# A change to a kernel

A Trainium2 kernel in raw Bass. Each change is traced through the code before it is run; then its result is given, and at the end why.

## The inputs

From the reference program:

~~~python
kernel_name = 'mk_prb_d1_jaxref_r4_92fa31'
~~~

The reference program's inputs, by name, type and shape:

~~~text
L0_attn_x: float32 [2, 1024, 512]
L0_attn_Wq: float32 [512, 512]
L0_attn_Wk: float32 [512, 512]
L0_attn_Wv: float32 [512, 512]
L0_attn_Wo: float32 [512, 512]
L0_ffn_router_weight: float32 [8, 512]
L0_ffn_e_score_correction_bias: float32 [8]
L0_ffn_gate_w: float32 [8, 352, 512]
L0_ffn_up_w: float32 [8, 352, 512]
L0_ffn_down_w: float32 [8, 512, 352]
L0_ffn_shared_gate_w: float32 [704, 512]
L0_ffn_shared_up_w: float32 [704, 512]
L0_ffn_shared_down_w: float32 [512, 704]
~~~

## The kernel

This version passes the check below. Parts that the changes do not touch are left out, as marked.

~~~python
import concourse.bass as bass
from concourse import mybir
from contextlib import ExitStack
F32 = mybir.dt.float32
F32R = mybir.dt.float32r
BF16 = mybir.dt.bfloat16
I32 = mybir.dt.int32
ALU = mybir.AluOpType
ACT = mybir.ActivationFunctionType
AX = mybir.AxisListType
B, S, D = 2, 1024, 512
T = B * S
H, DK = 16, 32
P = 128
NT = T // P
KC = D // P
TBW = 512
NTB = T // TBW
E, F = 8, 352
NSH = 2
NST = (2 * T + E * (P - 1)) // P
NSLOT = NST * P
FCH = [(0, 128), (128, 128), (256, 96)]
# ... lines 24 to 27 left out
def wait(eng, sem, value):
    if not (isinstance(value, int) and value <= 0):
        eng.wait_ge(sem, value)
def pipeline(eng, count, unroll, stages, back=0):
    deepest = max(lag for lag, _ in stages)
    first = max(1, -(-(deepest + back) // unroll))
    last = count // unroll
    def step(i, c):
        for lag, stage in stages:
            turn, at = divmod(c - lag, unroll)
            if isinstance(i, int):
                if 0 <= unroll * (i + turn) + at < count:
                    stage(i + turn, at)
            else:
                stage(i + turn, at)
    for i in range(min(first, last)):
        for c in range(unroll):
            step(i, c)
    if last > first:
        with eng.Fori(first, last) as i:
            for c in range(unroll):
                step(i, c)
    for c in range(count - unroll * last + deepest):
        step(last + c // unroll, c % unroll)
def moe_attention_kernel(nc, x, wqk, wv, wo, router, bias, gate, up, down, sgate, sup, sdown, out):
    qk_hi = nc.dram_tensor("qk_hi", [2 * D, T], F32, kind="Internal").ap()
    qk_lo = nc.dram_tensor("qk_lo", [2 * D, T], F32, kind="Internal").ap()
    v_dram = nc.dram_tensor("v_rows", [P, NT, H, 2 * DK], F32, kind="Internal").ap()
    row_dram = nc.dram_tensor("max_rows", [2 * H, S], F32, kind="Internal").ap()
    xn_dram = nc.dram_tensor("xn_rows", [T + P, D], F32, kind="Internal").ap()
    slots_dram = nc.dram_tensor("slots", [NSLOT, 2], F32, kind="Internal").ap()
    with ExitStack() as ctx:
        ident = ctx.enter_context(nc.sbuf_tensor("ident", [P, P], F32))
        slot_of = ctx.enter_context(nc.sbuf_tensor("slot_of", [P, NT, 2], I32))
        entry = ctx.enter_context(nc.sbuf_tensor("entry", [P, NT, 2, 2], F32))
        slot_table = ctx.enter_context(nc.sbuf_tensor("slot_table", [P, NST, 2], F32))
        expert_of = ctx.enter_context(nc.sbuf_tensor("expert_of", [P, NST], I32))
        with nc.sbuf_tensor("xt_hi", [P, KC, T], F32R) as xt_hi, \
                nc.sbuf_tensor("xt_lo", [P, KC, T], F32R) as xt_lo:
            norm_phase(nc, x, wv, xt_hi, xt_lo, ident, v_dram, xn_dram, out)
# ... lines 68 to 78 stand in the diff
            attend_phase(nc, ident, qk_hi, qk_lo, v_dram, row_dram, gate, up, g_sb, u_sb, attended)
            with nc.sbuf_tensor("d_sb", [P, E * len(FCH), D], F32) as d_sb:
                out_phase(nc, wo, down, ident, attended, d_sb, out)
                routed_phase(nc, ident, g_sb, u_sb, d_sb, slot_table, expert_of, xn_dram, attended,
                             out)
def allocator(nc, ctx):
    def sbuf(name, shape, dt=F32):
        return ctx.enter_context(nc.sbuf_tensor(name, shape, dt))
    def psum(name, shape):
        return ctx.enter_context(nc.psum_tensor(name, shape, F32))
# ... lines 89 to 94 stand in the diff
        U = 4
        x_tile = sbuf("x_tile", [P, U, D])
        stats = sbuf("stats", [P, U, 6])
        moments = sbuf("moments", [P, U, 2])
# ... lines 99 to 101 left out
        xn = sbuf("xn", [P, U, D])
        zeros = sbuf("zeros", [P, D])
        tile_hi = sbuf("tile_hi", [P, U, KC, P], F32R)
        tile_lo = sbuf("tile_lo", [P, U, KC, P], F32R)
        wv_raw = sbuf("wv_raw", [P, KC, D])
        wv_hi = sbuf("wv_hi", [P, KC, D], F32R)
        wv_lo = sbuf("wv_lo", [P, KC, D], F32R)
        v_stage = sbuf("v_stage", [P, U, H, 2 * DK], F32R)
        ps_t = [psum(f"ps_t{n}", [P, KC, P]) for n in range(U)]
        ps_v = [psum(f"ps_v{n}", [P, D]) for n in range(U)]
        x_loaded = [sem(f"x_loaded{n}") for n in range(U)]
# ... lines 113 to 134 left out
        zeros_ready = sem("zeros_ready")
        zeros_stored = sem("zeros_stored")
        with nc.Block() as block:
            @block.sync
            def _(sp):
                def load(i, c):
                    t = U * i + c
                    if isinstance(i, int) and i == 0 and c == U - 1:
                        sp.dma_start(wv_raw[:, :, :], wv).then_inc(wv_loaded, 16)
                    wait(sp, xn_ready, t - U + 1)
                    sp.dma_start(x_tile[:, c, :], x[bass.ds(t * P, P), :]).then_inc(x_loaded[c], 16)
                def store_xn(i, c):
                    t = U * i + c
                    wait(sp, xn_ready, t + 1)
                    sp.dma_start(xn_dram[bass.ds(t * P, P), :], xn[:, c, :]).then_inc(xn_stored[c], 16)
                def store_v(i, c):
                    t = U * i + c
# ... lines 152 to 161 stand in the diff
                    sp.wait_ge(v_stored[n], 16 * (NT // U))
            @block.gpsimd
            def _(pool):
                nc.gpsimd.memset(ident[:, :], 0.0).then_inc(ident_zeroed, 1)
# ... lines 166 to 170 left out
            def _(dve):
                def normalize(i, c):
                    t = U * i + c
                    wait(dve, x_loaded[c], 16 * (i + 1))
# ... lines 175 to 179 left out
                    nc.vector.tensor_scalar(var_eps[:, c:c + 1], moments[:, c, 1:2], EPS, None,
                                            ALU.add).then_inc(var_ready, 1)
                def scale(i, c):
# ... lines 183 to 188 left out
                    nc.vector.tensor_scalar(xn[:, c, :], x_tile[:, c, :], moments[:, c, 0:1],
                                            rstd[:, c:c + 1], ALU.subtract,
                                            ALU.mult).then_inc(xn_ready, 1)
                def lo(i, c):
# ... lines 193 to 196 left out
                    nc.vector.tensor_tensor(tile_lo[:, c], ps_t[c][:, :, :], tile_hi[:, c].bitcast(F32),
                                            ALU.subtract).then_inc(lo_ready, 1)
                def save_lo(i, c):
                    t = U * i + c
                    wait(dve, lo_ready, t + 1)
                    nc.vector.tensor_copy(xt_lo[:, :, bass.ds(t * P, P)], tile_lo[:, c]
                                          ).then_inc(lo_saved, 1)
                def v_lo(i, c):
# ... lines 205 to 207 left out
                    nc.vector.tensor_tensor(v[:, :, DK:], ps_v[c][:, :].rearrange("p (h d) -> p h d", h=H),
                                            v[:, :, 0:DK].bitcast(F32),
                                            ALU.subtract).then_inc(v_lo_ready, 1)
                nc.vector.memset(zeros[:, :], 0.0).then_inc(zeros_ready, 1)
                def split_wv(i, c):
                    if isinstance(i, int) and i == 0 and c == 0:
                        dve.wait_ge(wv_hi_ready, 1)
                        nc.vector.tensor_tensor(wv_lo[:, :, :], wv_raw[:, :, :],
                                                wv_hi[:, :, :].bitcast(F32),
                                                ALU.subtract).then_inc(wv_lo_ready, 1)
                pipeline(dve, NT, U, [(0, normalize), (0, scale), (1, lo), (1, split_wv), (1, save_lo),
                                      (3, v_lo)])
            @block.scalar
            def _(act):
                def split_wv(i, c):
                    if isinstance(i, int) and i == 0 and c == 0:
                        act.wait_ge(wv_loaded, 16)
                        nc.scalar.activation(wv_hi[:, :, :], wv_raw[:, :, :],
                                             ACT.Copy).then_inc(wv_hi_ready, 1)
# ... lines 227 to 231 left out
                def hi(i, c):
# ... lines 233 to 236 left out
                    nc.scalar.activation(tile_hi[:, c], ps_t[c][:, :, :], ACT.Copy).then_inc(hi_ready, 1)
                def save_hi(i, c):
                    t = U * i + c
                    wait(act, hi_ready, t + 1)
                    nc.scalar.activation(xt_hi[:, :, bass.ds(t * P, P)], tile_hi[:, c],
                                         ACT.Copy).then_inc(hi_saved, 1)
                def v_hi(i, c):
# ... lines 244 to 246 left out
                    nc.scalar.activation(v_stage[:, c, :, 0:DK],
                                         ps_v[c][:, :].rearrange("p (h d) -> p h d", h=H),
                                         ACT.Copy).then_inc(v_hi_ready, 1)
                pipeline(act, NT, U, [(0, root), (1, hi), (1, split_wv), (1, save_hi), (3, v_hi)])
            @block.tensor
            def _(pe):
# ... lines 253 to 271 left out
                    last.then_inc(v_done, 1)
                def first_multiply(i, c):
                    if isinstance(i, int) and i == 0 and c == 0:
                        pe.wait_ge(wv_lo_ready, 1)
# ... lines 276 to 282 stand in the diff
        CH = 2 * D // P
        w_raw = sbuf("w_raw", [P, U, KC, P])
        w_hi = sbuf("w_hi", [P, U, KC, P], F32R)
        w_lo = sbuf("w_lo", [P, U, KC, P], F32R)
        stage_hi = sbuf("stage_hi", [P, U, T], F32R)
        stage_lo = sbuf("stage_lo", [P, U, T], F32R)
# ... lines 289 to 295 stand in the diff
        G = E // 2
        group = sbuf("group", [P, NT, G])
        beats = sbuf("beats", [P, NT, E])
        rank = sbuf("rank", [P, NT, E])
# ... lines 300 to 304 left out
        ps_q = [psum(f"ps_q{n}", [P, TBW]) for n in range(NTB)]
# ... lines 306 to 310 left out
        stored = [sem(f"stored{n}") for n in range(U)]
# ... lines 312 to 319 left out
        w_hi_ready = sem("w_hi_ready")
        w_lo_ready = sem("w_lo_ready")
        q_done = sem("q_done")
        q_hi_ready = sem("q_hi_ready")
# ... lines 324 to 329 stand in the diff
        ranks_done = sem("ranks_done")
        with nc.Block() as block:
            @block.sync
            def _(sp):
                sp.dma_start(r_raw[:, :, :], router).then_inc(r_loaded, 16)
                sp.dma_start(bias_b[:, 0, :], bias.rearrange("(a e) -> a e", a=1).broadcast_to([P, E])).then_inc(bias_loaded, 16)
                def load(i, c):
                    t = U * i + c
                    wait(sp, w_lo_ready, t - U + 1)
                    sp.dma_start(w_raw[:, c], wqk[bass.ds(t, 1)].rearrange("a p k m -> (a p) k m")
                                 ).then_inc(w_loaded[c], 16)
                def store(i, c):
                    t = U * i + c
# ... lines 343 to 349 stand in the diff
            def _(act):
                act.wait_ge(r_loaded, 16)
                nc.scalar.activation(r_hi[:, :, :], r_raw[:, :, :], ACT.Copy).then_inc(r_hi_ready, 1)
                for n in range(NTB):
                    act.wait_ge(logits_done, n + 1)
                    nc.scalar.activation(logits_t[:, n * TBW:(n + 1) * TBW], ps_r[0:E, :],
                                         ACT.Copy).then_inc(logits_copied, 1)
                act.wait_ge(logits_turned, 1)
                nc.scalar.activation(score[:, :, :], ps_s[:, :, :], ACT.Sigmoid).then_inc(score_ready, 1)
                def split(i, c):
                    t = U * i + c
                    wait(act, w_loaded[c], 16 * (i + 1))
                    wait(act, q_done, NTB * (t - U + 1))
                    nc.scalar.activation(w_hi[:, c], w_raw[:, c], ACT.Copy).then_inc(w_hi_ready, 1)
                def evacuate(i, c):
                    t = U * i + c
                    wait(act, stored[c], 32 * i)
                    for n in range(NTB):
                        wait(act, q_done, NTB * t + n + 1)
                        nc.scalar.activation(stage_hi[:, c, n * TBW:(n + 1) * TBW], ps_q[n][:, :],
                                             ACT.Copy).then_inc(q_hi_ready, 1)
                pipeline(act, CH, U, [(0, split), (1, evacuate)])
            @block.tensor
            def _(pe):
                pe.wait_ge(r_lo_ready, 1)
                for n in range(NTB):
                    pe.wait_ge(logits_copied, n) if n else None
                    j = 0
                    for k in range(KC):
                        for a, b in ((r_hi, xt_hi), (r_lo, xt_hi), (r_hi, xt_lo)):
# ... lines 380 to 384 left out
                pe.wait_ge(logits_copied, NTB)
                for t in range(NT):
                    last = nc.tensor.transpose(ps_s[:, t, :], logits_t[:, t * P:(t + 1) * P],
                                               ident[0:E, 0:E])
                last.then_inc(logits_turned, 1)
                def multiply(i, c):
                    t = U * i + c
                    wait(pe, w_lo_ready, t + 1)
                    for n in range(NTB):
                        wait(pe, q_lo_ready, NTB * (t - 1) + n + 1)
                        j = 0
                        for k in range(KC):
                            for a, b in ((w_hi, xt_hi), (w_lo, xt_hi), (w_hi, xt_lo)):
# ... lines 398 to 402 left out
                pipeline(pe, CH, U, [(0, multiply)])
# ... lines 404 to 417 left out
            def _(pool):
# ... lines 419 to 428 left out
                def top2(value, n, flag):
                    then(nc.gpsimd.memset(rank[:, :, 0:n], 0.0))
                    for e in range(n):
                        then(nc.gpsimd.tensor_tensor(
                            lead[:, :, 0:n], value[:, :, e:e + 1].broadcast_to([P, NT, n]),
                            value[:, :, 0:n], ALU.subtract))
# ... lines 435 to 439 left out
                        then(nc.gpsimd.tensor_tensor(rank[:, :, 0:n], rank[:, :, 0:n],
                                                     beats[:, :, 0:n], ALU.add))
# ... lines 442 to 444 left out
                then(nc.gpsimd.tensor_tensor(biased[:, :, :], score[:, :, :],
                                             bias_b[:, :, :].broadcast_to([P, NT, E]), ALU.add))
                pairs = biased[:, :, :].rearrange("p t (g j) -> p t g j", j=2)
                then(nc.gpsimd.tensor_tensor(group[:, :, :], pairs[:, :, :, 0], pairs[:, :, :, 1],
                                             ALU.add))
                top2(group, G, group[:, :, :])
                for j in range(2):
                    then(nc.gpsimd.tensor_tensor(pairs[:, :, :, j], pairs[:, :, :, j],
# ... lines 453 to 458 stand in the diff
                nc.vector.tensor_tensor(r_lo[:, :, :], r_raw[:, :, :], r_hi[:, :, :].bitcast(F32),
                                        ALU.subtract).then_inc(r_lo_ready, 1)
                def split(i, c):
                    t = U * i + c
                    wait(dve, w_hi_ready, t + 1)
                    nc.vector.tensor_tensor(w_lo[:, c], w_raw[:, c], w_hi[:, c].bitcast(F32),
                                            ALU.subtract).then_inc(w_lo_ready, 1)
                def evacuate(i, c):
                    t = U * i + c
                    for n in range(NTB):
                        cols = slice(n * TBW, (n + 1) * TBW)
                        wait(dve, q_hi_ready, NTB * t + n + 1)
                        nc.vector.tensor_tensor(stage_lo[:, c, cols], ps_q[n][:, :],
                                                stage_hi[:, c, cols].bitcast(F32),
                                                ALU.subtract).then_inc(q_lo_ready, 1)
                pipeline(dve, CH, U, [(0, split), (1, evacuate)])
# ... lines 475 to 480 left out
                then(nc.vector.tensor_tensor(weight[:, :, :], chosen[:, :, :], score[:, :, :],
                                             ALU.mult))
                then(nc.vector.reduce_sum(total[:, :], weight[:, :, :], AX.X))
                then(nc.vector.tensor_scalar(total[:, :], total[:, :], 1e-20, None, ALU.add))
                then(nc.vector.reciprocal(total[:, :], total[:, :]))
                then(nc.vector.tensor_scalar(total[:, :], total[:, :], ROUTE_SCALE, None, ALU.mult))
                then(nc.vector.tensor_tensor(
                    weight[:, :, :], weight[:, :, :],
                    total[:, :].rearrange("p (t a) -> p t a", a=1).broadcast_to([P, NT, E]), ALU.mult))
                dve.wait_ge(ranks_done, 1)
                then(nc.vector.tensor_copy(earlier_of[:, :, :], ps_rank[:, :, :]))
                then(nc.vector.tensor_copy(count_of[:, :, :], ps_count[:, :, :]))
def attend_phase(nc, ident, q_hi, q_lo, v_dram, row_dram, gate, up, g_sb, u_sb, attended):
    HS = 4
    NB = 12
    U = HS * NB
# ... lines 497 to 516 left out
    assert all(BLOCKS[n][1] == 0 for n in STARTS) and ENDS[1] == NB - 1
    ROWS_BEFORE = {n: (n + TURN - ROW - ROW_LATER) // NB + 1 for n in ENDS}
    TURNS_BEFORE = sum((ROW - n - TURN - 1 + ROW_LATER) // NB + 1 for n in ENDS)
    DIAGONAL = [n for n, (qb, kt) in enumerate(BLOCKS) if kt >= 4 * qb]
# ... lines 521 to 526 left out
    with ExitStack() as ctx:
        sbuf, psum, sem = allocator(nc, ctx)
# ... lines 529 to 581 left out
        with nc.Block() as block:
            @block.sync
            def _(sp):
                def load_head(i, c):
# ... lines 586 to 588 left out
                    for n, (q_src, k_src) in enumerate(((q_hi, q_hi), (q_hi, q_lo), (q_lo, q_hi))):
                        rows = slice(n * DK, (n + 1) * DK)
# ... lines 591 to 609 left out
            def _(pool):
# ... lines 611 to 619 left out
                def lo(i, c):
# ... lines 621 to 625 left out
                    nc.gpsimd.tensor_tensor(prob_lo[:, c % NP, 0:w], prob[:, c % NP, 0:w],
                                            prob_hi[:, c % NP, 0:w].bitcast(F32),
                                            ALU.subtract).then_inc(lo_pool, 1)
                pipeline(pool, STEPS, U, [(0, lo)])
            @block.scalar
            def _(act):
# ... lines 632 to 643 left out
                def load_row(i, c):
# ... lines 645 to 648 left out
                    act.dma_start(qs[ROWS:ROWS + 1, c // NB, :].bitcast(F32),
                                  row_dram[bass.ds(g, 1), :]).then_inc(row_loaded[c // NB], 16)
# ... lines 651 to 658 left out
                def hi(i, c):
# ... lines 660 to 665 left out
                    nc.scalar.activation(prob_hi[:, c % NP, 0:w], prob[:, c % NP, 0:w],
                                         ACT.Copy).then_inc(hi_act, 1)
                def copy_o(i, c):
# ... lines 669 to 675 left out
                    nc.scalar.activation(o_copy[:, half, :], ps_o[half][0:VW, :],
                                         ACT.Copy).then_inc(o_copied, 1)
# ... lines 678 to 680 left out
            def _(dve):
# ... lines 682 to 697 left out
                def lo(i, c):
# ... lines 699 to 703 left out
                    nc.vector.tensor_tensor(prob_lo[:, c % NP, 0:w], prob[:, c % NP, 0:w],
                                            prob_hi[:, c % NP, 0:w].bitcast(F32),
                                            ALU.subtract).then_inc(lo_dve, 1)
                def hi(i, c):
# ... lines 708 to 715 left out
                def normalize(i, c):
# ... lines 717 to 727 left out
                    nc.vector.tensor_tensor(o_sum[:, :, :], ps_ot[:, :, 0:DK], o_part[:, :, :],
                                            ALU.add).then_inc(sum_ready, 1)
# ... lines 730 to 737 left out
                pipeline(dve, STEPS, U, [(LO, lo), (HI, hi), (NORM, normalize), (0, maximum)])
            @block.tensor
            def _(pe):
# ... lines 741 to 800 left out
                def turn_o(i, c):
# ... lines 802 to 808 left out
                    rows = HS * i + c // NB + ROWS_BEFORE[n]
                    wait(pe, row_ready, min(rows, B * H) if isinstance(rows, int) else rows)
# ... lines 811 to 814 left out
                pipeline(pe, STEPS, U, [(AHEAD, score), (0, maximum), (VALUE, value), (TURN, turn_o),
                                        (ROW, turn_row)])
def out_phase(nc, wo, down, ident, attended, d_sb, out):
    with ExitStack() as ctx:
# ... lines 819 to 825 stand in the diff
        a_tile = work[:, U:2 * U, :]
        y_tile = sbuf("y_tile", [P, U, D])
        a_hi = sbuf("a_hi", [P, U, KC, P], F32R)
        a_lo = sbuf("a_lo", [P, U, KC, P], F32R)
        ps_t = [psum(f"ps_at{n}", [P, KC, P]) for n in range(U)]
# ... lines 831 to 837 stand in the diff
        tile_ready = sem("a_tile_ready")
        turned = sem("a_turned")
        hi_ready = sem("a_hi_ready")
        lo_ready = sem("a_lo_ready")
        y_done = sem("a_y_done")
        added = sem("a_added")
# ... lines 844 to 858 stand in the diff
                    sp.dma_start(x_tile[:, c, :], out[bass.ds(t * P, P), :]).then_inc(x_loaded[c], 16)
                def store(i, c):
# ... lines 861 to 880 stand in the diff
                    t = U * i + c
                    wait(dve, turned, t - U + 1)
                    nc.vector.tensor_copy(a_tile[:, c, :], attended[:, bass.ds(t, 1), :]
                                          .rearrange("p a d -> p (a d)")).then_inc(tile_ready, 1)
                def lo(i, c):
                    t = U * i + c
                    wait(dve, hi_ready, t + 1)
                    nc.vector.tensor_tensor(a_lo[:, c], ps_t[c][:, :, :], a_hi[:, c].bitcast(F32),
                                            ALU.subtract).then_inc(lo_ready, 1)
                def add(i, c):
                    t = U * i + c
                    wait(dve, y_done, t + 1)
                    wait(dve, x_loaded[c], 16 * (i + 1))
# ... lines 894 to 904 stand in the diff
                    t = U * i + c
                    wait(pe, tile_ready, t + 1)
                    wait(pe, lo_ready, t - U + 1)
# ... lines 908 to 911 left out
                def multiply(i, c):
                    t = U * i + c
                    wait(pe, lo_ready, t + 1)
# ... lines 915 to 943 stand in the diff
        hid_lo = sbuf("hid_lo", [P, NF, TBW], F32R)
        tile_int = sbuf("tile_int", [P, NST], I32)
        tile_no = sbuf("tile_no", [P, NST, 1])
# ... lines 947 to 954 left out
        before = sbuf("before", [P, NT, E])
# ... lines 956 to 958 left out
        ps_y = [psum(f"ps_y{n}", [P, D]) for n in range(4)]
        placing = sem("placing")
        table_padded = sem("table_padded")
        loaded = sem("ffn_loaded")
        w_hi_ready = sem("ffn_w_hi")
        w_lo_ready = sem("ffn_w_lo")
# ... lines 965 to 970 left out
        y_done = sem("y_done")
        added = sem("added")
        stored = sem("out_stored")
        x_loaded = sem("acc_loaded")
# ... lines 975 to 1003 stand in the diff
                steps = [0]
                def then(instruction):
                    steps[0] += 1
                    instruction.then_inc(placing, 1)
                    pool.wait_ge(placing, steps[0])
                def fold(of, n, into):
                    while n > 2:
                        n //= 2
                        then(nc.gpsimd.tensor_tensor(of[:, :, 0:n], of[:, :, 0:n], of[:, :, n:2 * n],
                                                     ALU.add))
                    then(nc.gpsimd.tensor_tensor(into, of[:, :, 0:1], of[:, :, 1:2], ALU.add))
                then(nc.gpsimd.iota(pads[:, :], pattern=[[0, 1]], base=T, channel_multiplier=1))
                then(nc.gpsimd.memset(slot_table[:, :, 1], 0.0))
                nc.gpsimd.tensor_copy(slot_table[:, :, 0].bitcast(I32),
# ... lines 1018 to 1024 left out
                then(nc.gpsimd.tensor_tensor(
                    over[:, :, :], count_of[:, :, :].rearrange("p a e -> p e a")
                    .broadcast_to([P, E, NT]),
                    first_slot[:, :].rearrange("p (a t) -> p a t", a=1).broadcast_to([P, E, NT]),
                    ALU.subtract))
# ... lines 1030 to 1032 left out
                for e in range(1, E):
                    then(nc.gpsimd.tensor_tensor(first_tile[:, :, e:e + 1],
                                                 first_tile[:, :, e - 1:e], over[:, e - 1:e, 0:1],
                                                 ALU.add))
                then(nc.gpsimd.tensor_tensor(started[:, :, :], tile_no[:, :, :]
                                             .broadcast_to([P, NST, E]),
                                             first_tile[:, :, :].broadcast_to([P, NST, E]),
                                             ALU.subtract))
# ... lines 1041 to 1043 left out
                then(nc.gpsimd.tensor_scalar(started[:, :, 0:1], started[:, :, 0:1], -1.0, None,
                                             ALU.add))
                then(nc.gpsimd.tensor_copy(expert_of[:, :], started[:, :, 0]))
                then(nc.gpsimd.tensor_scalar(first_tile[:, :, :], first_tile[:, :, :], float(P),
                                             None, ALU.mult))
                then(nc.gpsimd.tensor_tensor(slot[:, :, :], earlier_of[:, :, :],
                                             first_tile[:, :, :].broadcast_to([P, NT, E]), ALU.add))
                then(nc.gpsimd.memset(before[:, :, 0:1], 0.0))
                for e in range(1, E):
                    then(nc.gpsimd.tensor_tensor(before[:, :, e:e + 1], before[:, :, e - 1:e],
                                                 chosen[:, :, e - 1:e], ALU.add))
                then(nc.gpsimd.tensor_tensor(before[:, :, :], before[:, :, :], chosen[:, :, :],
                                             ALU.mult))
                for n in (1, 0):
                    for of, into in ((weight, entry[:, :, n, 1:2]), (slot, slot_ab[:, :, n:n + 1])):
# ... lines 1059 to 1061 left out
                    if n:
                        then(nc.gpsimd.tensor_tensor(before[:, :, :], chosen[:, :, :],
                                                     before[:, :, :], ALU.subtract))
                    then(nc.gpsimd.tensor_copy(entry[:, :, n, 0].bitcast(I32), tokens[:, :]))
                then(nc.gpsimd.tensor_copy(slot_of[:, :, :], slot_ab[:, :, :]))
                pool.wait_ge(pads_stored, 16)
                n = 0
                for t in range(NT):
                    for k in range(2):
                        nc.gpsimd.indirect_dma_start(
                            slots_dram, bass.IndirectOffsetOnAxis(slot_of[:, t, k:k + 1], 0),
                            entry[:, t, k, :], None).then_inc(entries_stored, 16)
                        n += 16
                pool.wait_ge(entries_stored, n)
# ... lines 1076 to 1093 stand in the diff
                    for k, (f0, w) in enumerate(FCH):
                        n = NF * (NTB * e + tb) + k
                        wait(act, g_done, n + 1)
                        wait(act, hid_ready, n - 1)
                        s = (NF * tb + k) % 2
                        nc.scalar.activation(silu[0:w, s, :], ps_g[s][0:w, :], ACT.Silu).then_inc(silu_ready, 1)
                        wait(act, hid_ready, n + 1)
                        wait(act, y_done, 4 * (NTB * e + tb))
                        nc.scalar.activation(hid_hi[0:w, k, :], hid[0:w, 0, :], ACT.Copy).then_inc(hid_hi_ready, 1)
# ... lines 1103 to 1115 stand in the diff
                        t = 4 * tb + q
                        wait(dve, y_done, NT * e + t + 1)
                        wait(dve, added, NT * (e - 1) + t + 1)
                        nc.vector.tensor_tensor(acc[:, t, :], ps_y[q][:, :], acc[:, t, :],
                                                ALU.add).then_inc(added, 1)
                def block_e(i, c):
                    e = U * i + c
                    for tb in range(NTB):
                        for k, (f0, w) in enumerate(FCH):
                            n = NF * (NTB * e + tb) + k
                            s = (NF * tb + k) % 2
                            wait(dve, silu_ready, n + 1)
                            wait(dve, u_done, n + 1)
                            wait(dve, hid_lo_ready, n)
                            nc.vector.tensor_tensor(hid[0:w, 0, :], ps_u[s][0:w, :], silu[0:w, s, :],
                                                    ALU.mult).then_inc(hid_ready, 1)
                            wait(dve, hid_hi_ready, n + 1)
# ... lines 1133 to 1146 stand in the diff
                            n = NF * (NTB * e + tb) + k
                            s = (NF * tb + k) % 2
                            for ps, hi, lo, done, read in ((ps_g, g_hi, g_lo, g_done, silu_ready),
                                                           (ps_u, u_hi, u_lo, u_done, hid_ready)):
                                wait(pe, read, n - 1)
                                j = 0
                                for kc in range(KC):
                                    for a, b in ((hi, xt_hi), (lo, xt_hi), (hi, xt_lo)):
# ... lines 1155 to 1159 left out
                        for chunks in (range(NF - 1), (NF - 1,)):
                            wait(pe, hid_lo_ready, NF * (NTB * e + tb) + chunks[-1] + 1)
                            for q in range(4):
                                wait(pe, added, NT * e + 4 * tb + q - 3)
                                for k in chunks:
                                    w = FCH[k][1]
                                    for a, b in ((hid_hi, d_hi), (hid_hi, d_lo), (hid_lo, d_hi)):
                                        last = nc.tensor.matmul(
                                            ps_y[q][:, :], a[0:w, k, q * P:(q + 1) * P],
                                            b[0:w, c, k, :], start=(k == 0 and a is hid_hi and b is d_hi),
                                            stop=(k == NF - 1 and a is hid_lo))
                                if k == NF - 1:
                                    last.then_inc(y_done, 1)
                pipeline(pe, NSH, U, [(0, block_e)])
def routed_phase(nc, ident, g_sb, u_sb, d_sb, slot_table, expert_of, xn_dram, work, out):
    with ExitStack() as ctx:
        sbuf, psum, sem = allocator(nc, ctx)
        U = 8
        R = 4
        NF = len(FCH)
        rows = sbuf("rows", [P, U], I32)
        xg = work[:, 0:R, :]
        y = work[:, R:2 * R, :]
        xg_t = work[:, 2 * R:3 * R, :].rearrange("p u (k t) -> p u k t", k=KC)
        silu = sbuf("silu_r", [P, R, F])
        hid = sbuf("hid_r", [P, R, F])
        hid_t = sbuf("hid_t", [P, R, NF, P])
# ... lines 1187 to 1189 left out
        ps_h = psum("ps_ht", [P, NF, P])
        ps_y = [psum(f"ps_ry{n}", [P, D]) for n in range(2)]
# ... lines 1192 to 1200 left out
        y_done = sem("ry_done")
# ... lines 1202 to 1204 left out
        with nc.Block() as block:
            @block.gpsimd
            def _(pool):
                def gather(i, c):
# ... lines 1209 to 1212 left out
                    nc.gpsimd.indirect_dma_start(
                        xg[:, c % R, :], None, xn_dram,
                        bass.IndirectOffsetOnAxis(rows[:, c:c + 1], 0)).then_inc(gathered[c % R], 16)
                def scatter(i, c):
# ... lines 1217 to 1220 left out
                    nc.gpsimd.indirect_dma_start(
                        out, bass.IndirectOffsetOnAxis(rows[:, c:c + 1], 0), y[:, c % R, :], None,
                        compute_op=ALU.add).then_inc(scattered, 16)
                pipeline(pool, NST, U, [(0, gather), (3, scatter)])
                pool.wait_ge(scattered, 16 * NST)
            @block.scalar
            def _(act):
                def turn_x(i, c):
# ... lines 1229 to 1231 left out
                    nc.scalar.activation(xg_t[:, c % R], ps_t[:, :, :], ACT.Copy).then_inc(x_ready, 1)
# ... lines 1233 to 1240 left out
            def _(dve):
# ... lines 1242 to 1253 left out
                def turn_h(i, c):
                    j = U * i + c
                    wait(dve, h_turned, j + 1)
                    wait(dve, y_done, j - R + 1)
# ... lines 1258 to 1260 left out
                def weigh(i, c):
                    j = U * i + c
                    wait(dve, y_done, j + 1)
# ... lines 1264 to 1269 left out
            def _(pe):
# ... lines 1271 to 1299 left out
                def down(i, c):
# ... lines 1301 to 1309 left out
                    last.then_inc(y_done, 1)
                pipeline(pe, NST, U, [(2, turn_h), (0, turn_x), (1, gate_up), (2, down)], back=R)
def kernel(L0_attn_x, L0_attn_Wq, L0_attn_Wk, L0_attn_Wv, L0_attn_Wo, L0_ffn_router_weight,
# ... lines 1313 to 1325 left out
    a = {k: np.asarray(v) for k, v in dict(
# ... lines 1327 to 1329 left out
        sd=L0_ffn_shared_down_w).items()}
# ... lines 1331 to 1352 left out
~~~

## The check

Each version is built for the chip and then run in the instruction-level simulator with its race detector on. The run must end, and the outputs must be finite and agree with the reference within bounds. A version can fail by a data race, a semaphore race, a deadlock, NaN or inf, wrong values, a read of memory that it has not written, or a refusal by the build. The simulator fills memory that was never written with NaN and refuses most reads of bytes that still belong to an earlier tile. The race detector takes semaphore waits and drains, with what follows from them, as order. Queue order serves between TensorE's matmuls and transposes, except in the row-tile case below; on another engine it does not order a compute instruction's write after an earlier compute instruction's read, whatever the distance. It also counts as data races, when nothing orders them, two engines on one PSUM bank and 32-partition quadrant, reads included; two matmuls from different row tiles of one tiling mode into one bank and quadrant; and two Pool instructions in which different Q7 cores both read or both write the same 16 partitions, the cores being counted from each operand's start partition. A wait on an engine's compute instruction covers its earlier compute instructions. Most reads of SBUF or PSUM bytes last written under another tensor's name are refused, padding included.

## Change 1, to the kernel above

~~~diff
--- before.py
+++ after.py
@@ -68,11 +68,20 @@
             with nc.sbuf_tensor("chosen", [P, NT, E], F32) as chosen, \
                     nc.sbuf_tensor("weight", [P, NT, E], F32) as weight, \
                     nc.sbuf_tensor("earlier_of", [P, NT, E], F32) as earlier_of, \
-                    nc.sbuf_tensor("count_of", [P, 1, E], F32) as count_of:
+                    nc.sbuf_tensor("count_of", [P, 1, E], F32) as count_of, \
+                    ExitStack() as weights_ctx:
+                shared_w = []
+                for name, chunks, width in (("sg", KC, F), ("su", KC, F), ("sd", len(FCH), D)):
+                    shared_w.append(tuple(
+                        weights_ctx.enter_context(nc.sbuf_tensor(name + part, shape, dt))
+                        for part, shape, dt in (("_raw", [P, chunks, width], F32),
+                                                ("_hi", [P, NSH, chunks, width], F32R),
+                                                ("_lo", [P, NSH, chunks, width], F32R))))
                 project_phase(nc, wqk, router, bias, xt_hi, xt_lo, ident, chosen, weight,
-                              earlier_of, count_of, qk_hi, qk_lo)
-                shared_phase(nc, x, sgate, sup, sdown, xt_hi, xt_lo, chosen, weight, earlier_of,
-                             count_of, slot_of, entry, slot_table, expert_of, slots_dram, out)
+                              earlier_of, count_of, shared_w, sgate, sup, sdown, qk_hi, qk_lo)
+                shared_phase(nc, x, sgate, sup, sdown, shared_w, xt_hi, xt_lo, chosen, weight,
+                             earlier_of, count_of, slot_of, entry, slot_table, expert_of,
+                             slots_dram, out)
         g_sb = ctx.enter_context(nc.sbuf_tensor("g_sb", [P, E * KC, F], F32))
         u_sb = ctx.enter_context(nc.sbuf_tensor("u_sb", [P, E * KC, F], F32))
         with nc.sbuf_tensor("attended", [P, NT, D], F32) as attended:
@@ -89,6 +98,20 @@
     def sem(name):
         return ctx.enter_context(nc.semaphore(name))
     return sbuf, psum, sem
+def load_shared_block(sp, e, shared_w, gate, up, down, loaded):
+    for (raw, _, _), src in zip(shared_w, (gate, up)):
+        sp.dma_start(raw[:, :, :], src[e]).then_inc(loaded, 16)
+    raw = shared_w[2][0]
+    sp.dma_start(raw[:, 0:2, :], down[e, 0:2 * P, :].rearrange("(k p) d -> p k d", p=P)
+                 ).then_inc(loaded, 16)
+    sp.dma_start(raw[0:FCH[-1][1], 2, :], down[e, 2 * P:F, :]).then_inc(loaded, 16)
+def shared_parts(shared_w, e):
+    for raw, hi, lo in shared_w[:2]:
+        yield raw[:, :, :], hi[:, e], lo[:, e]
+    raw, hi, lo = shared_w[2]
+    w = FCH[-1][1]
+    yield raw[:, 0:2, :], hi[:, e, 0:2], lo[:, e, 0:2]
+    yield raw[0:w, 2, :], hi[0:w, e, 2], lo[0:w, e, 2]
 def norm_phase(nc, x, wv, xt_hi, xt_lo, ident, v_dram, xn_dram, out):
     with ExitStack() as ctx:
         sbuf, psum, sem = allocator(nc, ctx)
@@ -152,10 +175,12 @@
                     wait(sp, v_lo_ready, t + 1)
                     sp.dma_start(v_dram[:, bass.ds(t, 1)].rearrange("p a h d -> p (a h) d"),
                                  v_stage[:, c].bitcast(F32)).then_inc(v_stored[c], 16)
-                pipeline(sp, NT, U, [(0, load), (3, store_xn), (5, store_v)])
-                sp.wait_ge(zeros_ready, 1)
-                sp.dma_start(xn_dram[T:, :], zeros[:, :]).then_inc(zeros_stored, 16)
-                sp.dma_start(out[T:, :], zeros[:, :]).then_inc(zeros_stored, 16)
+                def store_zeros(i, c):
+                    if isinstance(i, int) and i == 1 and c == 0:
+                        sp.wait_ge(zeros_ready, 1)
+                        sp.dma_start(xn_dram[T:, :], zeros[:, :]).then_inc(zeros_stored, 16)
+                        sp.dma_start(out[T:, :], zeros[:, :]).then_inc(zeros_stored, 16)
+                pipeline(sp, NT, U, [(0, load), (0, store_zeros), (3, store_xn), (5, store_v)])
                 sp.wait_ge(zeros_stored, 32)
                 for n in range(U):
                     sp.wait_ge(xn_stored[n], 16 * (NT // U))
@@ -276,7 +301,7 @@
                     multiply(i, c)
                 pipeline(pe, NT, U, [(0, transpose), (1, first_multiply)])
 def project_phase(nc, wqk, router, bias, xt_hi, xt_lo, ident, chosen, weight, earlier_of, count_of,
-                  qk_hi, qk_lo):
+                  shared_w, sgate, sup, sdown, qk_hi, qk_lo):
     with ExitStack() as ctx:
         sbuf, psum, sem = allocator(nc, ctx)
         U = 2
@@ -289,7 +314,7 @@
         r_raw = sbuf("r_raw", [P, KC, E])
         r_hi = sbuf("r_hi", [P, KC, E], F32R)
         r_lo = sbuf("r_lo", [P, KC, E], F32R)
-        logits_t = sbuf("logits_t", [E, T])
+        logits_t = stage_lo[0:E, U - 1, :].bitcast(F32)
         bias_b = sbuf("bias_b", [P, 1, E])
         score = sbuf("score", [P, NT, E])
         biased = sbuf("biased", [P, NT, E])
@@ -324,6 +349,9 @@
         q_lo_ready = sem("q_lo_ready")
         routing = sem("routing")
         weighing = sem("weighing")
+        shared_loaded = sem("shared_loaded")
+        shared_hi_ready = sem("shared_hi_ready")
+        shared_lo_ready = sem("shared_lo_ready")
         ones_ready = sem("ones_ready")
         earlier_ready = sem("earlier_ready")
         chosen_ready = sem("chosen_ready")
@@ -343,7 +371,10 @@
                     wait(sp, q_lo_ready, NTB * (t + 1))
                     sp.dma_start(qk_hi[bass.ds(t * P, P), :], stage_hi[:, c].bitcast(F32)).then_inc(stored[c], 16)
                     sp.dma_start(qk_lo[bass.ds(t * P, P), :], stage_lo[:, c].bitcast(F32)).then_inc(stored[c], 16)
-                pipeline(sp, CH, U, [(0, load), (2, store)])
+                def load_shared(i, c):
+                    if isinstance(i, int) and i == 0 and c == U - 1:
+                        load_shared_block(sp, 0, shared_w, sgate, sup, sdown, shared_loaded)
+                pipeline(sp, CH, U, [(0, load), (0, load_shared), (2, store)])
                 for n in range(U):
                     sp.wait_ge(stored[n], 32 * (CH // U))
             @block.scalar
@@ -453,6 +484,12 @@
                                                  group[:, :, :], ALU.mult))
                 top2(biased, E, chosen[:, :, :])
                 nc.gpsimd.tensor_copy(chosen_bf[:, :, :], chosen[:, :, :]).then_inc(chosen_ready, 1)
+                pool.wait_ge(shared_loaded, 64)
+                for n, (raw, hi, lo) in enumerate(shared_parts(shared_w, 0)):
+                    nc.gpsimd.tensor_copy(hi, raw).then_inc(shared_hi_ready, 1)
+                    pool.wait_ge(shared_hi_ready, n + 1)
+                    nc.gpsimd.tensor_tensor(lo, raw, hi.bitcast(F32),
+                                            ALU.subtract).then_inc(shared_lo_ready, 1)
             @block.vector
             def _(dve):
                 dve.wait_ge(r_hi_ready, 1)
@@ -819,7 +856,7 @@
         sbuf, psum, sem = allocator(nc, ctx)
         U = 2
         work = sbuf("work", [P, 2 * U, D])
-        wo_raw = work
+        wo_raw = d_sb[:, E * len(FCH) - KC:, :]
         wo_hi = sbuf("wo_hi", [P, KC, D], F32R)
         wo_lo = sbuf("wo_lo", [P, KC, D], F32R)
         x_tile = work[:, 0:U, :]
@@ -831,7 +868,7 @@
         ps_y = [psum(f"ps_ay{n}", [P, D]) for n in range(U)]
         x_loaded = [sem(f"xr_loaded{n}") for n in range(U)]
         y_stored = [sem(f"y_stored{n}") for n in range(U)]
-        wo_loaded = sem("wo_loaded")
+        wo_loaded = [sem(f"wo_loaded{k}") for k in range(KC)]
         down_loaded = sem("down_loaded")
         wo_hi_ready = sem("wo_hi_ready")
         wo_lo_ready = sem("wo_lo_ready")
@@ -844,15 +881,15 @@
         with nc.Block() as block:
             @block.sync
             def _(sp):
-                sp.dma_start(wo_raw[:, :, :], wo).then_inc(wo_loaded, 16)
+                for k in range(KC):
+                    sp.dma_start(wo_raw[:, k, :], wo[:, k, :]).then_inc(wo_loaded[k], 16)
                 TAIL = FCH[-1][1]
-                for e in range(E):
+                def load_down(e):
                     at = len(FCH) * e
                     sp.dma_start(d_sb[:, at:at + 2, :], down[e, 0:2 * P, :]
                                  .rearrange("(k p) d -> p k d", p=P)).then_inc(down_loaded, 16)
                     sp.dma_start(d_sb[0:TAIL, at + 2, :], down[e, 2 * P:F, :]
                                  ).then_inc(down_loaded, 16)
-                sp.wait_ge(wo_lo_ready, 1)
                 def load(i, c):
                     t = U * i + c
                     wait(sp, added, t - U + 1)
@@ -861,20 +898,31 @@
                     t = U * i + c
                     wait(sp, added, t + 1)
                     sp.dma_start(out[bass.ds(t * P, P), :], y_tile[:, c, :]).then_inc(y_stored[c], 16)
-                pipeline(sp, NT, U, [(0, load), (3, store)])
+                def load_downs(i, c):
+                    if isinstance(i, int) and i <= 1:
+                        e = U * i + c
+                        if e == 0:
+                            sp.wait_ge(wo_lo_ready, KC)
+                        load_down(2 * e)
+                        load_down(2 * e + 1)
+                pipeline(sp, NT, U, [(0, load), (1, load_downs), (3, store)])
                 sp.wait_ge(down_loaded, 32 * E)
                 for n in range(U):
                     sp.wait_ge(y_stored[n], 16 * (NT // U))
             @block.scalar
             def _(act):
-                act.wait_ge(wo_loaded, 16)
-                nc.scalar.activation(wo_hi[:, :, :], wo_raw[:, :, :], ACT.Copy).then_inc(wo_hi_ready, 1)
                 def hi(i, c):
                     t = U * i + c
                     wait(act, turned, t + 1)
                     wait(act, y_done, t - U + 1)
                     nc.scalar.activation(a_hi[:, c], ps_t[c][:, :, :], ACT.Copy).then_inc(hi_ready, 1)
-                pipeline(act, NT, U, [(0, hi)])
+                def split_wo(i, c):
+                    if isinstance(i, int) and i == 0 and c == 0:
+                        for k in range(KC):
+                            act.wait_ge(wo_loaded[k], 16)
+                            nc.scalar.activation(wo_hi[:, k, :], wo_raw[:, k, :],
+                                                 ACT.Copy).then_inc(wo_hi_ready, 1)
+                pipeline(act, NT, U, [(0, hi), (0, split_wo)])
             @block.vector
             def _(dve):
                 def copy(i, c):
@@ -894,11 +942,14 @@
                     wait(dve, y_stored[c], 16 * i)
                     nc.vector.tensor_tensor(y_tile[:, c, :], ps_y[c][:, :], x_tile[:, c, :],
                                             ALU.add).then_inc(added, 1)
-                dve.wait_ge(wo_hi_ready, 1)
-                nc.vector.tensor_tensor(wo_lo[:, :, :], wo_raw[:, :, :], wo_hi[:, :, :].bitcast(F32),
-                                        ALU.subtract).then_inc(wo_lo_ready, 1)
-                dve.wait_ge(wo_lo_ready, 1)
-                pipeline(dve, NT, U, [(0, copy), (1, lo), (2, add)])
+                def split_wo(i, c):
+                    if isinstance(i, int) and i == 0 and c == 0:
+                        for k in range(KC):
+                            dve.wait_ge(wo_hi_ready, k + 1)
+                            nc.vector.tensor_tensor(wo_lo[:, k, :], wo_raw[:, k, :],
+                                                    wo_hi[:, k, :].bitcast(F32),
+                                                    ALU.subtract).then_inc(wo_lo_ready, 1)
+                pipeline(dve, NT, U, [(0, copy), (1, lo), (1, split_wo), (2, add)])
             @block.tensor
             def _(pe):
                 def turn(i, c):
@@ -915,29 +966,22 @@
                     wait(pe, added, t - U + 1)
                     n = 0
                     for k in range(KC):
+                        if isinstance(i, int) and i == 0 and c == 0:
+                            pe.wait_ge(wo_lo_ready, k + 1)
                         for a, b in ((a_hi, wo_hi), (a_hi, wo_lo), (a_lo, wo_hi)):
                             last = nc.tensor.matmul(ps_y[c][:, :], a[:, c, k, :], b[:, k, :],
                                                     start=(n == 0), stop=(n == 3 * KC - 1))
                             n += 1
                     last.then_inc(y_done, 1)
-                pe.wait_ge(wo_lo_ready, 1)
                 pipeline(pe, NT, U, [(0, turn), (1, multiply)])
-def shared_phase(nc, x, gate, up, down, xt_hi, xt_lo, chosen, weight, earlier_of, count_of,
-                 slot_of, entry, slot_table, expert_of, slots_dram, out):
+def shared_phase(nc, x, gate, up, down, shared_w, xt_hi, xt_lo, chosen, weight, earlier_of,
+                 count_of, slot_of, entry, slot_table, expert_of, slots_dram, out):
     with ExitStack() as ctx:
         sbuf, psum, sem = allocator(nc, ctx)
         U = 2
         NF = len(FCH)
         acc = sbuf("acc", [P, NT, D])
-        g_raw = sbuf("g_raw", [P, KC, F])
-        u_raw = sbuf("u_raw", [P, KC, F])
-        d_raw = sbuf("d_raw", [P, NF, D])
-        g_hi = sbuf("g_hi", [P, U, KC, F], F32R)
-        g_lo = sbuf("g_lo", [P, U, KC, F], F32R)
-        u_hi = sbuf("u_hi", [P, U, KC, F], F32R)
-        u_lo = sbuf("u_lo", [P, U, KC, F], F32R)
-        d_hi = sbuf("d_hi", [P, U, NF, D], F32R)
-        d_lo = sbuf("d_lo", [P, U, NF, D], F32R)
+        (_, g_hi, g_lo), (_, u_hi, u_lo), (_, d_hi, d_lo) = shared_w
         silu = sbuf("silu", [P, 2, TBW])
         hid = sbuf("hid", [P, 1, TBW])
         hid_hi = sbuf("hid_hi", [P, NF, TBW], F32R)
@@ -975,29 +1019,19 @@
         pads_stored = sem("pads_stored")
         entries_stored = sem("entries_stored")
         table_loaded = sem("table_loaded")
-        WEIGHTS = ((g_raw, g_hi, g_lo), (u_raw, u_hi, u_lo), (d_raw, d_hi, d_lo))
-        TAIL = FCH[-1][1]
+        assert NSH == 2
         with nc.Block() as block:
             @block.sync
             def _(sp):
-                def load(i, c):
-                    e = U * i + c
-                    wait(sp, w_lo_ready, 4 * e)
-                    for raw, src in ((g_raw, gate), (u_raw, up)):
-                        sp.dma_start(raw[:, :, :], src[bass.ds(e, 1)].rearrange("a p k f -> (a p) k f")
-                                     ).then_inc(loaded, 16)
-                    rows = down[bass.ds(e, 1)].rearrange("a f d -> (a f) d")
-                    sp.dma_start(d_raw[:, 0:2, :], rows[0:2 * P, :].rearrange("(k p) d -> p k d", p=P)
-                                 ).then_inc(loaded, 16)
-                    sp.dma_start(d_raw[0:TAIL, 2, :], rows[2 * P:F, :]).then_inc(loaded, 16)
+                load_shared_block(sp, 1, shared_w, gate, up, down, loaded)
                 sp.dma_start(acc[:, :, :], x.rearrange("(t p) d -> p t d", p=P)).then_inc(x_loaded, 16)
-                pipeline(sp, NSH, U, [(0, load)])
                 sp.wait_ge(table_padded, 1)
                 sp.dma_start(slots_dram.rearrange("(j p) a -> p j a", p=P), slot_table[:, :, :]
                              ).then_inc(pads_stored, 16)
-                sp.wait_ge(added, NSH * NT)
-                for t in range(NT):
-                    sp.dma_start(out[t * P:(t + 1) * P, :], acc[:, t, :]).then_inc(stored, 16)
+                for tb in range(NTB):
+                    sp.wait_ge(added, (NSH - 1) * NT + 4 * (tb + 1))
+                    for t in range(4 * tb, 4 * (tb + 1)):
+                        sp.dma_start(out[t * P:(t + 1) * P, :], acc[:, t, :]).then_inc(stored, 16)
                 sp.wait_ge(stored, 16 * NT)
             @block.gpsimd
             def _(pool):
@@ -1076,18 +1110,11 @@
                 pool.dma_start(slot_table[:, :, :], slots_dram.rearrange("(j p) a -> p j a", p=P)
                                ).then_inc(table_loaded, 16)
                 pool.wait_ge(table_loaded, 16)
-            def weight_parts(c):
-                for raw, hi, lo in WEIGHTS[:2]:
-                    yield raw[:, :, :], hi[:, c], lo[:, c]
-                yield d_raw[:, 0:2, :], d_hi[:, c, 0:2], d_lo[:, c, 0:2]
-                yield d_raw[0:TAIL, 2, :], d_hi[0:TAIL, c, 2], d_lo[0:TAIL, c, 2]
             @block.scalar
             def _(act):
-                def split(i, c):
-                    e = U * i + c
-                    wait(act, loaded, 64 * (e + 1))
-                    wait(act, y_done, NT * (e - U + 1))
-                    for raw, hi, lo in weight_parts(c):
+                def split_next():
+                    act.wait_ge(loaded, 64)
+                    for raw, hi, lo in shared_parts(shared_w, 1):
                         nc.scalar.activation(hi, raw, ACT.Copy).then_inc(w_hi_ready, 1)
                 def chunks(i, c, tb):
                     e = U * i + c
@@ -1103,13 +1130,14 @@
                 def block_e(i, c):
                     for tb in range(NTB):
                         chunks(i, c, tb)
-                pipeline(act, NSH, U, [(0, split), (1, block_e)])
+                        if c == 0 and tb == 0:
+                            split_next()
+                pipeline(act, NSH, U, [(0, block_e)])
             @block.vector
             def _(dve):
-                def split(i, c):
-                    e = U * i + c
-                    for n, (raw, hi, lo) in enumerate(weight_parts(c)):
-                        wait(dve, w_hi_ready, 4 * e + n + 1)
+                def split_next():
+                    for n, (raw, hi, lo) in enumerate(shared_parts(shared_w, 1)):
+                        dve.wait_ge(w_hi_ready, n + 1)
                         nc.vector.tensor_tensor(lo, raw, hi.bitcast(F32), ALU.subtract).then_inc(w_lo_ready, 1)
                 def add(e, i, c, tb):
                     for q in range(4):
@@ -1133,14 +1161,17 @@
                             nc.vector.tensor_tensor(hid_lo[0:w, k, :], hid[0:w, 0, :],
                                                     hid_hi[0:w, k, :].bitcast(F32),
                                                     ALU.subtract).then_inc(hid_lo_ready, 1)
+                        if c == 0 and tb == 0:
+                            dve.wait_ge(x_loaded, 16)
                         add(e, i, c, tb)
-                dve.wait_ge(x_loaded, 16)
-                pipeline(dve, NSH, U, [(0, split), (1, block_e)])
+                        if c == 0 and tb == 0:
+                            split_next()
+                pipeline(dve, NSH, U, [(0, block_e)])
             @block.tensor
             def _(pe):
                 def block_e(i, c):
                     e = U * i + c
-                    wait(pe, w_lo_ready, 4 * (e + 1))
+                    wait(pe, w_lo_ready, 4 * e)
                     for tb in range(NTB):
                         toks = slice(tb * TBW, (tb + 1) * TBW)
                         for k, (f0, w) in enumerate(FCH):
~~~

### Trace

1. Hunks in order.
 - Top level: `sg/su/sd` with `_raw`, `_hi`, `_lo` are allocated around project and shared; signatures change.
 - Helpers: `load_shared_block` (4 DMAs, +64) and `shared_parts` (4 parts).
 - norm: the zero stores move into pipeline stage `store_zeros`.
 - project: `logits_t` becomes a view of `stage_lo`; three semaphores are new; SP gets `load_shared`; Pool splits block 0.
 - out_phase: `wo_raw` becomes d_sb chunks 20..23; `wo_loaded` becomes one semaphore per chunk; down loads move into stage `load_downs`; the wo split is staged per chunk on ACT, DVE and PE.
 - shared: its weight tensors go; block 1 is loaded at the start and split after tb 0 of block 0; `x_loaded` wait moves; out is stored per tb.

2. Space in project, bytes per partition. xt: 2 x 32768 = 65536. sg and su: 5632 + 2 x 11264 = 28160 each; sd: 6144 + 2 x 12288 = 30720; sum 87040. w_raw/hi/lo 12288, stages 32768. Subtotal 197632. ident, slot_of, entry, slot_table, expert_of: 1364. chosen and its fellows 1568. r tensors 384. bias_b, score, biased, group, beats, rank: 2336. Total 203284, against about 208 KiB. About 9.5 KB is left for the small tensors of the unprinted lines, and dropping `logits_t` saved 8192. In shared the same weight sizes merely change owner, so there is no growth.

3. norm, `store_zeros`: SP's lags are 0, 0, 3, 5, so deepest is 5, unroll 4, first = ceil(5/4) = 2. The Python trips are i = 0 and 1, so lag 0 at i = 1, c = 0 is called with an int. It is issued once; `zeros_ready` comes from a memset ahead of DVE's pipeline. Both DMAs are covered by `sp.wait_ge(zeros_stored, 32)`. Sound.

4. `logits_t = stage_lo[0:E, U - 1, :].bitcast(F32)`: shape [8, 2048], same tensor name. Could DVE's evacuation of t = 1 overwrite it before PE has read it? That write waits `q_hi_ready`, which follows `q_done` of a matmul issued after all transposes on PE; a wait on an engine's compute instruction covers its earlier compute ones. Ordered.

5. project, `load_shared`: SP lags 0, 0, 2, unroll 2, first = 1. At i = 0, c = 1 the int test `c == U - 1` holds and four DMAs are issued. Pool waits the full 64. Each `hi` copy is followed by `pool.wait_ge(shared_hi_ready, n + 1)` before the subtraction reads it. All operands are SBUF and start at partition 0; the tail uses 96 rows on both sides, so unwritten rows of sd_raw are not read.

6. Does anything wait on `shared_lo_ready`? No printed line does, and PE's `wait(pe, w_lo_ready, 4 * e)` is 0 for e = 0. Order then rests on the end of project's `nc.Block()`; xt_hi, written by ACT in norm and read by PE in project, crosses a Block end likewise. What that exit emits is not printed, so no fault can be founded here.

7. shared: count 2, unroll 2, lag 0 gives first = last = 1, so block_e(0,0), block_e(0,1). ACT does tb 0, then `split_next` waits `loaded` 64, which SP issued first. DVE does tb 0, waits `x_loaded`, adds, then splits on `w_hi_ready` 1..4. PE enters e = 1 at `w_lo_ready` 4. None of these depends on PE's block 1, so there is no cycle. SP's store for tb waits `added` 16 + 4(tb+1), DVE's in-order count for exactly those tiles.

8. out_phase, the start. SP issues four wo chunk loads, then load(0,0). At i = 0, c = 1: load(0,1), then load_downs(0,0) waits `wo_lo_ready` KC. ACT does hi(0,0), then splits four chunks on their own semaphores; DVE at c = 1 does copy, lo(0,0), then its split. PE's first multiply waits chunk by chunk. No stage here needs a down load, so this wait is met. Chunks 20..23 are overwritten only by experts 6 and 7, behind that same wait.

9. Are all eight experts loaded? The stage list is `[(0, load), (1, load_downs), (3, store)]`, so deepest = 3, unroll = 2, `first = max(1, -(-3 // 2))` = 2 and `last` = 8. The Python trips are i = 0 and 1 only; `with eng.Fori(first, last) as i` takes 2..7 with i not an int. For lag 1, `divmod(c - 1, 2)` is (-1, 1) at c = 0 and (0, 0) at c = 1.
 - i = 0, c = 0: index -1, skipped.
 - i = 0, c = 1: load_downs(0, 0), e = 0, experts 0 and 1.
 - i = 1, c = 0: load_downs(0, 1), e = 1, experts 2 and 3.
 - i = 1, c = 1: load_downs(1, 0), e = 2, experts 4 and 5.
 - load_downs(1, 1) is due at loop trip i = 2, c = 0, which falls inside the Fori. There the argument is the loop value minus 1, and `isinstance(i, int) and i <= 1` is false while the body is traced. Nothing is emitted.
 - The tail after the loop has i of 8 and more; its lag-1 calls give i = 7 or higher, so `i <= 1` fails.

10. Six experts are therefore loaded: 12 DMAs, `down_loaded` ends at 192. The line `sp.wait_ge(down_loaded, 32 * E)` asks for 256. The printed increments are only those two in `load_down`; the semaphore is local to this phase. SP can never pass.

11. Do the other int-gated stages share this? ACT `split_wo` has lag 0, first 1, trip i = 0. DVE has deepest 2, first 1; its lag-1 call (0,0) falls at i = 0, c = 1. PE's multiply(0,0) likewise. All fire with ints; only `load_downs` spills over.

12. Weighing. Missing chunks 18..23 would leave routed_phase without the down weights of experts 6 and 7, but SP's wait stands before the end of out_phase's Block and is never met on any schedule. The earlier phases show no certain fault. The forecast is a hang at `sp.wait_ge(down_loaded, 32 * E)`, with 192 of 256 reached.

Verdict before the run: it deadlocks (chance of passing: 3 in 100).

### Result

The version deadlocked.

~~~text
DeadlockException: Deadlock detected!
simulate(): machine quiescent with 5 timeline(s) still parked — deadlock:
  The program has branches, so an instruction said to be still to come may never run.
  Core 0: SP is stuck at I-6820 (EventSemaphore, just after kernel.py:900): down_loaded (Sem223) is 192 and must be >= 256. Everything found on this core that adds to it has run; SP I-6750 (DMACopy, kernel.py:891) is the last in program order.
  Core 0: DVE is stuck at I-7046 (EventSemaphore, just before kernel.py:1276): barrier_Pool_Activation_PE_DVE_SP_release (Sem97) is 0 and must be >= 1. PL I-7051 (EventSemaphore) would add 4, but comes 1 instruction after I-7050, where PL is stuck; 1 more instruction would add to it.
  Core 0: ACT is stuck at I-7042 (EventSemaphore, just before kernel.py:1263): barrier_Pool_Activation_PE_DVE_SP_release (Sem97) is 0 and must be >= 1. PL I-7051 (EventSemaphore) would add 4, but comes 1 instruction after I-7050, where PL is stuck; 1 more instruction would add to it.
  Core 0: PE is stuck at I-7044 (EventSemaphore, just before kernel.py:1307): barrier_Pool_Activation_PE_DVE_SP_release (Sem97) is 0 and must be >= 1. PL I-7051 (EventSemaphore) would add 4, but comes 1 instruction after I-7050, where PL is stuck; 1 more instruction would add to it.
  Core 0: PL is stuck at I-7050 (EventSemaphore): barrier_Pool_Activation_PE_DVE_SP_gather (Sem96) is 3 and must be >= 4. SP I-7047 (Drain, just after kernel.py:900) would add 1, but comes 2 instructions after I-6820, where SP is stuck; 4 more instructions would add to it.
~~~

## Trying a fix

Steps 9 and 10 found this: `down_loaded` (Sem223) stays at 192 under SP's wait for 256. The lag 1 of `load_downs` set it off. The repair can issue all four turns while `i` is an int; lag 0 does so. The other engines are parked only behind SP at the barrier.

~~~diff
--- before.py
+++ after.py
@@ -906,5 +906,5 @@
                         load_down(2 * e)
                         load_down(2 * e + 1)
-                pipeline(sp, NT, U, [(0, load), (1, load_downs), (3, store)])
+                pipeline(sp, NT, U, [(0, load), (0, load_downs), (3, store)])
                 sp.wait_ge(down_loaded, 32 * E)
                 for n in range(U):
~~~

At lag 0 the trips i = 0 and 1 give e = 0 to 3, hence 16 DMAs and 256. The `wo_lo_ready` wait now precedes load(0, 1), but the wo split needs no x load, so no cycle arises. It still precedes every overwrite of chunks 20 to 23. No space changes. What remains is a race elsewhere that the deadlock hid; the traced handoffs look ordered. Chance of passing: 91 in 100.

The patched version passed the check.

The run confirms that changing the lag alone removes the deadlock, and the check found no race or wrong value hidden behind it; the patched version was not run on a chip. The patch cures the fault, with the final wait unchanged. It gives up issuing load(0, 1) ahead of the wait on `wo_lo_ready`. Keeping lag 1 and calling `load_down(6)` and `load_down(7)` after SP's `pipeline` would also supply the missing count.

## Why change 1 failed

The rule comes from `pipeline` in the code: where the Fori's `i` is not an int, as here, a stage gated on `isinstance(i, int)` emits only those calls that fall outside the Fori, in the peeled trips or in the tail, and here `i <= 1` shuts out the tail too. A lag shifts the early calls toward the Fori, where they vanish while the code is traced. Before the change, `for e in range(E):` stood ahead of SP's pipeline and issued every down load, whatever the lags. A chip would hang as well, since no instruction supplies the missing 64 (not run there).

The trace in hindsight. Step 9 decided it, by running the lag-1 calls by hand; step 10 turned them into the count that the message reports. Step 6 rested on the unprinted exit of `nc.Block()`: the message now shows an all-engine barrier with an SP `Drain` at such a Block's end, which answers that doubt. Step 2's sum omitted unprinted tensors; the build accepted the kernel, so space held. The int-gated stages of steps 3 and 5 are left untouched and pass in the patched version.

To carry over. When one-time work is gated on `isinstance(i, int)` inside a software pipeline, list every call at its lag against the trips that run outside the Fori, the peeled ones and any tail that the gate admits, and multiply the calls that remain by their increments before believing the final wait.
